# A change to a kernel

A Trainium2 kernel in raw Bass. Each change is traced through the code before it is run; then its result is given, and at the end why.

## The inputs

The reference program's inputs, by name, type and shape:

~~~text
L0_attn_x: float32 [8, 512, 128]
L0_attn_w_qkv: float32 [384, 128]
L0_attn_b_qkv: float32 [384]
L0_attn_w_out: float32 [128, 128]
L0_attn_b_out: float32 [128]
L0_ffn_w_gate: float32 [352, 128]
L0_ffn_w_up: float32 [352, 128]
L0_ffn_w_down: float32 [128, 352]
L1_attn_slope_rate: float32 [8, 1, 1]
L1_attn_qkvu_w: float32 [512, 128]
L1_attn_qkvu_b: float32 [512]
L1_attn_out_w: float32 [128, 128]
L1_attn_out_b: float32 [128]
L1_attn_theta: float32 [8, 1, 16]
L1_ffn_w_gate: float32 [352, 128]
L1_ffn_w_up: float32 [352, 128]
L1_ffn_w_down: float32 [128, 352]
L2_attn_Wq: float32 [128, 128]
L2_attn_Wk: float32 [128, 128]
L2_attn_Wv: float32 [128, 128]
L2_attn_Wo: float32 [128, 128]
L2_attn_pek: float32 [257, 8]
L2_attn_pev: float32 [257, 8]
L2_ffn_wqkv: float32 [2, 128, 1536]
L2_ffn_q_scale: float32 [2, 64]
L2_ffn_k_scale: float32 [2, 64]
L2_ffn_wo: float32 [2, 512, 128]
L2_ffn_ln_g: float32 [2, 128]
L2_ffn_ln_b: float32 [2, 128]
L2_ffn_w1: float32 [2, 128, 682]
L2_ffn_b1: float32 [2, 682]
L2_ffn_w2: float32 [2, 341, 128]
L2_ffn_b2: float32 [2, 128]
L3_attn_wq: float32 [128, 128]
L3_attn_bq: float32 [128]
L3_attn_wu: float32 [128, 128]
L3_attn_bu: float32 [128]
L3_ffn_router_w: float32 [8, 128]
L3_ffn_w1: float32 [8, 128, 512]
L3_ffn_w2: float32 [8, 512, 128]
~~~

## The kernel

This version passes the check below. Parts that the changes do not touch are left out, as marked.

~~~python
from contextlib import ExitStack
import numpy as np
import concourse.bass as bass
from concourse import mybir
F32 = mybir.dt.float32
BF16 = mybir.dt.bfloat16
I32 = mybir.dt.int32
U32 = mybir.dt.uint32
ALU = mybir.AluOpType
ACT = mybir.ActivationFunctionType
AX = mybir.AxisListType
P = 128
B, S, D = 8, 512, 128
NT = B * S // P
TB = S // P
H = 16
# ... lines 17 to 104 left out
def layernorm_stage(nc, stage, X, XN, XNT, ident):
    with Scope(nc, stage) as s:
# ... lines 107 to 115 left out
        def _(dve):
# ... lines 117 to 119 left out
            dve.tensor_tensor(mean[:], st[:, :, 1], st[:, :, 4], ALU.add)
            dve.tensor_tensor(t1[:], st[:, :, 1], st[:, :, 4], ALU.subtract)
            dve.tensor_tensor(var[:], st[:, :, 2], st[:, :, 5], ALU.add)
# ... lines 123 to 125 left out
            dve.tensor_scalar(var[:], var[:], 1.0 / D, LN_EPS, ALU.mult, ALU.add)
            dve.drain()
            dve.scalar_tensor_tensor(var[:], t1[:], 0.25, var[:], ALU.mult, ALU.add).then_inc(var_ready, 1)
# ... lines 129 to 135 left out
            dve.tensor_scalar(t1[:], t1[:], -0.5, 1.5, ALU.mult, ALU.add)
# ... lines 137 to 151 left out
        def _(act):
            act.wait_ge(var_ready, 1)
            act.activation(rstd[:], var[:], ACT.Sqrt).then_inc(sd_ready, 1)
            act.sem_inc(xt_copied, 1)
# ... lines 156 to 161 left out
        def _(pool):
            pool.sem_inc(xn_copied, 1)
# ... lines 164 to 169 left out
        def _(pe):
            pe.sem_inc(xt_ready, 1)
# ... lines 172 to 190 left out
def transpose_weights(nc, stage, ident, jobs):
    n = len(jobs)
    with Scope(nc, stage) as s:
# ... lines 194 to 196 left out
        turned, copied = s.sem("turned"), s.sem("copied")
        block = s.block()
        @block.sync
        def _(sp):
            for i, (src, dst) in enumerate(jobs):
                if i >= 2:
                    sp.wait_ge(turned, i - 1)
# ... lines 204 to 206 left out
        def _(pe):
            for i, (src, dst) in enumerate(jobs):
# ... lines 209 to 212 left out
                pe.transpose(pt[0:b, i % 2, 0:a], ring[0:a, i % 2, 0:b], ident[0:a, 0:a]).then_inc(turned, 1)
        @block.scalar
        def _(act):
            for i, (src, dst) in enumerate(jobs):
                a, b = src.shape
                act.wait_ge(turned, i + 1)
                act.activation(dst, pt[0:b, i % 2, 0:a], ACT.Copy).then_inc(copied, 1)
def softmax_heads(nc, stage, ident, qd3, kd3, out_d, mode, masks=None, extra=None, vall=None, skew=None):
# ... lines 221 to 224 left out
    with Scope(nc, stage) as s:
# ... lines 226 to 242 left out
        scores_ready, max_ready, probs_ready = s.sem("scores_ready"), s.sem("max_ready"), s.sem("probs_ready")
# ... lines 244 to 273 left out
        def _(sp):
# ... lines 275 to 295 left out
            def load_bias(hd, h):
                sp.wait_ge(rel_stored[h], 16 * visits(hd))
                sp.sem_inc(sp_passed, 1)
                if not (isinstance(hd, int) and hd < 4):
                    sp.wait_ge(max_ready, 4 * (hd - 3))
# ... lines 301 to 310 left out
            def load_band(hd, h, visit):
                sp.wait_ge(band_stored[h], 16 * (visit + 1))
                sp.sem_inc(sp_passed, 1)
# ... lines 314 to 349 left out
        def _(pool):
# ... lines 351 to 356 left out
            pool.sem_inc(init_done, 1)
# ... lines 358 to 499 left out
        def _(dve):
            def quad(b, u, prev):
                sl = u % 2
                qd = 4 * b + u
                for n in range(16):
# ... lines 505 to 507 left out
                    if skew is not None:
# ... lines 509 to 514 left out
                        else:
                            dve.sem_inc(dve_passed, 1)
                        win = s_ps[:, n % 4, w - ww:w]
                        dve.tensor_tensor_reduce(win, win, BIAS[:, h, j, 2 * P - ww:2 * P], 1.0,
                                                 far_max[:, n:n + 1] if w > ww else -3.0e38, ALU.add, ALU.max, nmax[:, n:n + 1])
                        dve.drain()
                        dve.tensor_scalar(nmax[:, n:n + 1], nmax[:, n:n + 1], -1.0, None, ALU.mult).then_inc(max_ready, 1)
# ... lines 522 to 526 left out
                    else:
                        dve.tensor_reduce(nmax[:, n:n + 1], s_ps[:, n % 4, 0:width(n % 4)], AX.X, ALU.max,
                                          negate=True).then_inc(max_ready, 1)
# ... lines 530 to 544 left out
        def _(act):
# ... lines 546 to 548 left out
            def quad(b, u, prev):
# ... lines 550 to 557 left out
                for n in range(16):
                    N = 16 * qd + n
                    w = width(n % 4)
                    act.wait_ge(max_ready, N + 1)
# ... lines 562 to 602 left out
def project_out(nc, stage, X, out_d, w, bias, ones_row, full):
    with Scope(nc, stage) as s:
# ... lines 605 to 608 left out
        normed, y_ready, added = s.sem("normed"), s.sem("y_ready"), s.sem("added")
# ... lines 610 to 632 left out
        def _(dve):
            dve.sem_inc(added, 1)
# ... lines 635 to 639 left out
            with dve.Fori(0, B // 2) as i:
                for u in range(2):
                    norm(2 * i + u, u, i)
                for u in range(2):
                    b = 2 * i + u
                    dve.wait_ge(y_ready, 2 + b)
                    dve.tensor_tensor(X[:, ds(4 * b, TB), :].rearrange("p a f -> p (a f)"), y_ps[:, u, :],
                                      X[:, ds(4 * b, TB), :].rearrange("p a f -> p (a f)"), ALU.add).then_inc(added, 1)
        @block.tensor
        def _(pe):
            pe.sem_inc(y_ready, 1)
            with pe.Fori(0, B // 2) as i:
                for u in range(2):
                    b = 2 * i + u
                    pe.wait_ge(normed, b + 1)
                    pe.wait_ge(added, 1 + 2 * i)
# ... lines 656 to 743 left out
def turned_attention(nc, stage, X, qd3, kd3, od, rd, w, bias, ident_bf, full, scale=1.0, vall=None, fixed=None,
# ... lines 745 to 747 left out
    with Scope(nc, stage) as s:
# ... lines 749 to 762 left out
        scores_ready, max_ready, hilo = s.sem("scores_ready"), s.sem("max_ready"), s.sem("hilo")
# ... lines 764 to 772 left out
        normed, y_ready, added = s.sem("normed"), s.sem("y_ready"), s.sem("added")
# ... lines 774 to 798 left out
        def freed(kind, k):
            return {"s": max_ready, "m": mt_copied, "v": vr_ready, "y": added}[kind], k + 1
# ... lines 801 to 891 left out
        def _(pool):
            pool.wait_ge(bias_loaded, 16)
            pool.tensor_tensor(X[:], X[:], bass.AP(BIAS[:].tensor, BIAS[:].offset, [list(BIAS[:].ap[0]), [0, NT], [1, D]]), ALU.add).then_inc(biased, 1)
# ... lines 895 to 1020 left out
        def _(dve):
# ... lines 1022 to 1026 left out
            for t in range(-LEAD, END):
                a = t + LEAD
                if a < STEPS:
# ... lines 1030 to 1032 left out
                    dve.tensor_reduce(NM[:, T % 2, j, p, :], s_ps[:, ring["s", a] % 2, :, 0:width(j)], AX.X, ALU.max,
                                      negate=True).then_inc(max_ready, 1)
# ... lines 1035 to 1046 left out
                if y is not None:
# ... lines 1048 to 1051 left out
                    dve.tensor_tensor(x, s_ps[:, ring["y", y] % 2, 0, 0:2 * P], x, ALU.add).then_inc(added, 1)
# ... lines 1053 to 1089 left out
def bcast(ap, n):
    return bass.AP(ap.tensor, ap.offset, [list(d) for d in ap.ap] + [[0, n]])
# ... lines 1092 to 1095 left out
def fp4(dve, x, q, sc, inv, t, m):
# ... lines 1097 to 1107 left out
    dve.tensor_tensor(blocks(t), blocks(x), bcast(inv, FP4_BLOCK), ALU.mult)
# ... lines 1109 to 1113 left out
    dve.tensor_tensor(t, t, m, ALU.add)
# ... lines 1115 to 1117 left out
    return dve.tensor_tensor(blocks(q), blocks(t), bcast(sc, FP4_BLOCK), ALU.mult)
CH = [(0, P), (P, P), (2 * P, FF - 2 * P)]
def fp4_weights(nc, stage, ident, w_gate, w_up, w_down, WGU, WD):
    with Scope(nc, stage) as s:
# ... lines 1122 to 1125 left out
        loaded, rounded, turned, copied = s.sem("loaded"), s.sem("rounded"), s.sem("turned"), s.sem("copied")
# ... lines 1127 to 1143 left out
        def _(pe):
            for k, (i, c0, n, r, dst) in enumerate(turns):
# ... lines 1146 to 1148 left out
                pe.transpose(pt[0:n, k % 2, 0:r], raw[0:r, i, c0:c0 + n], ident[0:r, 0:r]).then_inc(turned, 1)
        @block.scalar
        def _(act):
            for k, (i, c0, n, r, dst) in enumerate(turns):
                act.wait_ge(turned, k + 1)
                act.activation(dst, pt[0:n, k % 2, 0:r], ACT.Copy).then_inc(copied, 1)
def fp4_ffn(nc, stage, X, XN, ident, WGU, WD):
    NBX, NBH = S // FP4_BLOCK, TB * FF // FP4_BLOCK
    with Scope(nc, stage) as s:
# ... lines 1158 to 1169 left out
        def _(dve):
# ... lines 1171 to 1174 left out
            dve.sem_inc(y_added, 1)
            round_x(0)
            def batch(b, more):
# ... lines 1178 to 1188 left out
                dve.tensor_tensor(xs, y_ps[:], xs, ALU.add).then_inc(y_added, 1)
# ... lines 1190 to 1236 left out
def newton_rstd(dve, rstd, var, t):
# ... lines 1238 to 1241 left out
    dve.tensor_scalar(t, t, -0.5, 1.5, ALU.mult, ALU.add)
    dve.drain()
    return dve.tensor_tensor(rstd, rstd, t, ALU.mult)
def linear_attention(nc, stage, X, XNT, ident, c, slope, theta, bias, out_bias, WT, WO):
    with Scope(nc, stage) as s:
# ... lines 1247 to 1271 left out
        names = ("loaded", "tables_a", "tables_b", "tables_c", "qk_ready", "silu_done", "feat_ready", "vu_ready", "vu_copied", "kt_ready",
                 "kt_copied", "st_ready", "cb_ready", "e_ready", "ed_ready", "o_ready", "ob_ready",
                 "uo_ready", "ut_ready", "ut_copied", "y_ready", "y_copied", "ms_ready", "sd_ready")
        (loaded, tables_a, tables_b, tables_c, qk_ready, silu_done, feat_ready, vu_ready, vu_copied, kt_ready, kt_copied, st_ready,
         cb_ready, e_ready, ed_ready, o_ready, ob_ready, uo_ready, ut_ready, ut_copied, y_ready,
# ... lines 1277 to 1282 left out
        def _(sp):
# ... lines 1284 to 1297 left out
            sp.sem_inc(tables_a, 1)
# ... lines 1299 to 1304 left out
        def _(dve):
# ... lines 1306 to 1314 left out
            dve.tensor_scalar(kk[:], ang[:], float(1 / (2 * np.pi)), c["quarter"][:, 0:1], ALU.mult, ALU.add)
            dve.drain()
            dve.tensor_scalar(kk[:], kk[:], ROUND, None, ALU.add)
# ... lines 1318 to 1320 left out
            for part in TWO_PI:
                dve.scalar_tensor_tensor(ang[:], kk[:], -part, ang[:], ALU.mult, ALU.add)
                dve.drain()
            dve.tensor_scalar(ang[:], ang[:], c["quarter"][:, 1:2], None, ALU.add)
# ... lines 1325 to 1327 left out
            dve.sem_inc(tables_b, 1)
            dve.wait_ge(tables_c, 1)
            with dve.Fori(0, B) as b:
# ... lines 1331 to 1338 left out
                for g in range(2):
                    dve.tensor_tensor(CB[:, g, 0:3, :], CB[:, g, 0:3, :], vu_ps[:, g, 192:384].rearrange("p (j d) -> p j d", d=64), ALU.add)
# ... lines 1341 to 1354 left out
                dve.tensor_reduce(MS[:, ds(4 * b, TB)], OB[:].rearrange("p (j f) -> p j f", j=TB), AX.X, ALU.add)
# ... lines 1356 to 1358 left out
            dve.tensor_scalar(MS[:], MS[:], 1.0 / D, 1e-6, ALU.mult, ALU.add).then_inc(ms_ready, 1)
# ... lines 1360 to 1365 left out
            dve.tensor_tensor(X[:], X[:], bt, ALU.add)
            dve.drain()
            with dve.Fori(0, NT) as t:
                xs = X[:, ds(t, 1), :].rearrange("p a f -> p (a f)")
                dve.scalar_tensor_tensor(xs, YP[:, ds(t, 1), :].rearrange("p a f -> p (a f)"), RT[:, ds(t, 1)], xs,
                                         ALU.mult, ALU.add)
        @block.scalar
        def _(act):
# ... lines 1374 to 1379 left out
            with act.Fori(0, B) as b:
# ... lines 1381 to 1390 left out
                act.wait_ge(o_ready, b + 1)
# ... lines 1392 to 1397 left out
        def _(pe):
            pe.wait_ge(tables_b, 1)
            pe.sem_inc(vu_ready, 1)
            def batch(i, u):
# ... lines 1402 to 1443 left out
                last.then_inc(o_ready, 1)
# ... lines 1445 to 1456 left out
def relative_tables(nc, stage, ident, pek, pev, skew_base, skew_d, rel_k, rel_v):
    with Scope(nc, stage) as s:
# ... lines 1459 to 1464 left out
        loaded, less_far, turned, split, stored, stacked = (
            s.sem(n) for n in ("loaded", "less_far", "turned", "split", "stored", "stacked"))
# ... lines 1467 to 1485 left out
        def _(dve):
# ... lines 1487 to 1492 left out
            dve.sem_inc(less_far, 1)
            dve.wait_ge(turned, 1)
# ... lines 1495 to 1498 left out
        def _(pe):
            pe.wait_ge(less_far, 1)
            pe.transpose(pt[0:HD, 0:P], near[:, 0, :], ident[:]).then_inc(turned, 1)
# ... lines 1502 to 1507 left out
def route(nc, stage, XNT, routerT, c, COEF):
    with Scope(nc, stage) as s:
# ... lines 1510 to 1527 left out
        def _(pe):
            pe.sem_inc(logits_ready, 1)
# ... lines 1530 to 1542 left out
        def _(act):
            act.sem_inc(logits_copied, 1)
# ... lines 1545 to 1552 left out
        def _(dve):
# ... lines 1554 to 1562 left out
            dve.tensor_tensor(E1[:], L[:], bcast(m[:], NE), ALU.subtract).then_inc(shifted, 1)
            dve.wait_ge(exped, 1)
            step(dve.tensor_reduce(m[:], E1[:], AX.X, ALU.add))
            step(dve.reciprocal(m[:], m[:]))
            step(dve.tensor_tensor(E1[:], E1[:], bcast(m[:], NE), ALU.mult))
            for k, v in enumerate((v1, v2)):
                step(dve.tensor_reduce(v[:], E1[:], AX.X, ALU.max))
                step(dve.tensor_tensor(T1[:], E1[:], bcast(v[:], NE), ALU.is_equal))
                step(dve.tensor_tensor(T1[:], T1[:], iota, ALU.mult))
                step(dve.tensor_reduce(idx[:], T1[:], AX.X, ALU.min))
                dve.tensor_tensor(OHs[k][:], iota, bcast(idx[:], NE), ALU.is_equal).then_inc(onehot_ready, 1)
                dve.drain()
                if k == 0:
                    step(dve.scalar_tensor_tensor(E1[:], OHs[0][:], -2.0, E1[:], ALU.mult, ALU.add))
            step(dve.tensor_tensor(gs[:], v1[:], v2[:], ALU.add))
            step(dve.reciprocal(gs[:], gs[:]))
            for k, v in enumerate((v1, v2)):
# ... lines 1580 to 1582 left out
                step(dve.tensor_tensor_scan(pre[:].rearrange("p e t -> p (e t)"), keep_scan[:].rearrange("p e t -> p (e t)"),
                                            tot[:].rearrange("p e t -> p (e t)"), 0.0, ALU.mult, ALU.add))
                step(dve.tensor_tensor(CUM[:], c_ps[:, k, 0:NT * NE].rearrange("p (t e) -> p t e", e=NE),
                                       pre[:].rearrange("p e t -> p t e"), ALU.add))
                step(dve.tensor_tensor(CUM[:], CUM[:], OHs[k][:], ALU.mult))
                step(dve.tensor_reduce(pos[:], CUM[:], AX.X, ALU.add))
# ... lines 1589 to 1591 left out
                step(dve.tensor_tensor(T1[:], OHs[k][:], bcast(pos[:], NE), ALU.mult))
                step(dve.tensor_tensor(COEF[:], COEF[:], T1[:], ALU.add))
def experts(nc, stage, X, XNT, COEF, W1, W2):
    NF = EF // P
    with Scope(nc, stage) as s:
# ... lines 1597 to 1624 left out
            batch(0)
            with pe.Fori(1, B) as b:
                batch(b)
        @block.scalar
        def _(act):
            def batch(b):
                for e in range(NE):
                    n = NE * b + e
                    if not (isinstance(b, int) and n < 2):
                        act.wait_ge(y_ready, n - 1)
                    for f in range(NF):
                        act.wait_ge(h_ready, NF * n + f + 1)
                        act.activation(HT[:, e % 2, f, :], h_ps[:, f, :], ACT.Gelu).then_inc(h_gelu, 1)
            batch(0)
            with act.Fori(1, B) as b:
                batch(b)
        @block.vector
        def _(dve):
            cf = COEF[:].rearrange("p t e -> p (t e)")
            with dve.Fori(0, B) as b:
                for e in range(NE):
                    dve.wait_ge(y_ready, NE * b + e + 1)
                    for j in range(TB):
                        xs = X[:, ds(4 * b + j, 1), :].rearrange("p a f -> p (a f)")
                        last = dve.scalar_tensor_tensor(xs, y_ps[:, e % 2, j * P:(j + 1) * P], cf[:, ds((4 * b + j) * NE + e, 1)], xs,
                                                        ALU.mult, ALU.add)
                    last.then_inc(y_added, 1)
                    dve.drain()
LOCH = 8
LHID = 341
LINNER = LOCH * 64
# ... lines 1656 to 1662 stand in the diff
END = PERIOD * (NV - 1) + FEED + 7
RSQRT = float(0x5F3759DF)
def rsqrt_seed(dve, y, x):
    dve.tensor_scalar(y.bitcast(I32), x.bitcast(I32), 1, None, ALU.logical_shift_right)
    dve.drain()
    return dve.tensor_scalar(y.bitcast(I32), y.bitcast(I32), -1.0, RSQRT, ALU.mult, ALU.add)
def rsqrt_steps(eng, y, x, t):
    for _ in range(3):
        eng.tensor_tensor(t, y, y, ALU.mult)
        eng.drain()
        eng.tensor_tensor(t, t, x, ALU.mult)
        eng.drain()
        eng.tensor_scalar(t, t, -0.5, 1.5, ALU.mult, ALU.add)
        eng.drain()
        last = eng.tensor_tensor(y, y, t, ALU.mult)
        eng.drain()
    return last
def local_network(nc, stage, X, XNT, YT, ident, c, w):
    with Scope(nc, stage) as s:
        WQKV, WO = s.sb("WQKV", [P, 2, 3 * LINNER]), s.sb("WO", [P, 2, 4, P])
        W1, W2 = s.sb("W1", [P, 2, 2 * LHID]), s.sb("W2", [P, 2, 3, P])
        B1, B2, GB = s.sb("B1", [P, 2, 2, 3]), s.sb("B2", [P, 2]), s.sb("GB", [P, 2, 2])
        TAB = c["TAB"]
        centre, ones, mean_of = s.sb("centre", [P, P]), s.sb("ones", [P, P]), s.sb("mean_of", [P, 1])
        HT = s.sb("HT", [P, S])
        SQ, T2 = s.sb("SQ", [P, 2, LINNER]), s.sb("T2", [P, 2, LINNER])
        QK = s.sb("QK", [P, TB, 2, LINNER])
        V = s.sb("V", [P, 2, TB, 2, LINNER])
        NRM, RN, NT1 = s.sb("NRM", [P, TB, 2, LOCH]), s.sb("RN", [P, TB, 2, LOCH]), s.sb("NT1", [P, TB, 2, LOCH])
        QT, KT = s.sb("QT", [P, 4, S]), s.sb("KT", [P, 4, LQ + S])
        MX, SM = s.sb("MX", [P, 2, LOCH]), s.sb("SM", [P, 2, LOCH])
        PB, PT = s.sb("PB", [P, 2, LOCH, P]), s.sb("PT", [P, 2, LOCH, P])
        OT, Y2 = s.sb("OT", [P, 4, S]), s.sb("Y2", [P, S])
        H2, VE, H2N = s.sb("H2", [P, S]), s.sb("VE", [P, S]), s.sb("H2N", [P, S])
        VAR, RS, TN, DIAG = s.sb("VAR", [P, TB]), s.sb("RS", [P, TB]), s.sb("TN", [P, TB]), s.sb("DIAG", [P, TB, P])
# ... lines 1698 to 1704 stand in the diff
        m = {n: s.sem(n) for n in names}
        v_shifted = [s.sem("v_shifted0"), s.sem("v_shifted1")]
        block = s.block()
        def heads(a):
            return a.rearrange("p (h d) -> p h d", h=LOCH)
        def over_heads(a, lo, n):
            return bass.AP(a.tensor, a.offset + lo, [list(a.ap[0]), [0, LOCH], [1, n]])
        def at(t, d):
            v = (t - d) // PERIOD
            return v if (t - d) % PERIOD == 0 and 0 <= v < NV else None
        def stream(v):
            cols = slice(v % B * S, (v % B + 1) * S)
            return XNT[:, cols] if v < B else YT[:, cols]
        where = {}
        def freed(kind, v, a=0, i=0):
            n = 2 * (TB * v + a) + i + 1
            return {"q": (m["turned"], n), "v": (m["v_copied"], TB * v + a + 1), "t": (m["qkt_copied"], n),
                    "s": (m["probs_ready"], TB * v + a + 1), "pa": (m["pt_act"], TB * v + a + 1),
                    "pd": (m["pt_dve"], TB * v + a + 1), "o": (m["o_copied"], TB * v + a + 1), "w": (m["y2_ready"], v + 1),
                    "ce": (m["hn_ready"], v + 1), "var": (m["vseed_ready"], v + 1), "rs": (m["rs_copied"], v + 1),
                    "gate": (m["gelu_ready"], 3 * v + a + 1), "up": (m["fh_ready"], 3 * v + a + 1),
                    "f": (m["y_done"], v + 1), "x": (m["x_done"], v - B + 1)}[kind]
        @block.tensor
        def _(pe):
            holder, until = {}, [0] * 8
            def take(n, t, *key):
                bank = min(range(0, 8, n), key=lambda k: max(until[k:k + n]))
                for k in range(bank, bank + n):
                    if k in holder:
                        pe.wait_ge(*freed(*holder[k]))
                    holder[k], until[k] = key, t
                where[key] = bank
                return ps[:, bank, :] if n == 1 else ps[:, bank:bank + 2, :]
            def scores(v, j, t):
                both = take(2, t + 1, "s", v, j)
                pe.wait_ge(m["qkt_copied"], 2 * (TB * v + j) + 2)
# ... lines 1741 to 1749 left out
                last.then_inc(m["s_ready"], 1)
            def turn_probs(v, j, t):
                n = TB * v + j
                halves = take(1, t + 1, "pa", v, j), take(1, t + 1, "pd", v, j)
# ... lines 1754 to 1757 left out
            def attend(v, j, t):
                n = TB * v + j
                out = take(1, t + 1, "o", v, j)
                if j == 0:
                    pe.wait_ge(v_shifted[v % 2], 32 * (v // 2 + 1))
                pe.wait_ge(m["pt_act"], n + 1)
                pe.wait_ge(m["pt_dve"], n + 1)
                for q in range(4):
                    for blk in range(2):
                        for par in range(2):
                            h = 2 * q + par
                            last = pe.matmul(out[64 * par:64 * par + 64, q * P + LQ * blk:q * P + LQ * blk + LQ],
                                             V[:, v % 2, j, 1 - blk, 64 * h:64 * h + 64], PT[:, j % 2, 4 * par + q, LQ * blk:LQ * blk + LQ],
                                             start=True, stop=True)
                last.then_inc(m["o_ready"], 1)
            def project(v, j, i, t):
                out = take(1, t + 1, "v", v, j) if i == 2 else take(1, t + 1, "q", v, j, i)
                if j == 0 and i == 0:
                    pe.wait_ge(m["ht_ready"], v + 1)
                pe.matmul(out, HT[:, j * P:(j + 1) * P], WQKV[:, v // B, i * LINNER:(i + 1) * LINNER], start=True, stop=True).then_inc(m["q_ready"], 1)
            def turn_qk(v, j, i, t):
                out = take(1, t + 1, "t", v, j, i)
                pe.wait_ge(m["qk_scaled"], 2 * (TB * v + j) + i + 1)
                for q in range(4):
                    last = pe.transpose(out[:, q * P:(q + 1) * P], QK[:, j, i, q * P:(q + 1) * P], ident[:])
                last.then_inc(m["qkt_ready"], 1)
            pe.wait_ge(m["weights_in"], 1)
            pe.wait_ge(m["zeros_made"], 1)
            for n in range(2):
                for i in range(2):
                    for k, (c0, r) in enumerate(LCHUNKS):
                        last = pe.matmul(ps[0:r, 0, 6 * n + 3 * i + k:6 * n + 3 * i + k + 1], W1[:, n, i * LHID + c0:i * LHID + c0 + r], GB[:, n, 1:2],
                                         start=True, stop=True)
            last.then_inc(m["shift_ready"], 1)
# ... lines 1792 to 1799 stand in the diff
                    v = at(t, ATTEND + 4 * j)
                    if v is not None:
                        scores(v, j, t)
                    v = at(t, ATTEND + 3 + 4 * j)
                    if v is not None:
                        turn_probs(v, j, t)
# ... lines 1806 to 1816 stand in the diff
                    pe.wait_ge(m["o_copied"], TB * (v + 1))
                    for q in range(4):
                        last = pe.matmul(out, WO[:, v // B, q, :], OT[:, q, :], start=(q == 0), stop=(q == 3))
# ... lines 1820 to 1826 stand in the diff
                if v is not None:
                    out = take(1, t + 1, "var", v)
                    pe.wait_ge(m["cs_ready"], v + 1)
                    for j in range(TB):
                        last = pe.matmul(out[:, j:j + 1], VE[:, j * P:(j + 1) * P], mean_of[:], start=True, stop=True)
                    last.then_inc(m["var_ready"], 1)
                v = at(t, NORM + 5)
                if v is not None:
                    out = take(1, t + 1, "rs", v)
                    pe.wait_ge(m["diag_ready"], v + 1)
                    pe.matmul(out, ones[:], DIAG[:].rearrange("p j f -> p (j f)"), start=True, stop=True).then_inc(m["rs_ready"], 1)
                for step, kind in ((FEED, "gate"), (FEED + 1, "up")):
                    v = at(t, step)
                    if v is not None:
                        pe.wait_ge(m["hn_ready"], v + 1)
                        for k, (c0, n) in enumerate(LCHUNKS):
                            out = take(1, t + 1, kind, v, k)
                            cols = (LHID if kind == "gate" else 0) + c0
                            pe.matmul(out[0:n], W1[:, v // B, cols:cols + n], H2N[:], start=True, stop=True).then_inc(m[f"{kind}_ready"], 1)
                v = at(t, FEED + 3)
                if v is not None:
                    out = take(1, t + 1, "f", v)
                    pe.wait_ge(m["fh_ready"], 3 * (v + 1))
                    for k, (c0, n) in enumerate(LCHUNKS):
                        last = pe.matmul(out, W2[0:n, v // B, k, :], FH[0:n, k, :], start=(k == 0), stop=(k == 2))
                    last.then_inc(m["f_ready"], 1)
                v = at(t, FEED + 5)
                if v is not None and v >= B:
                    out = take(1, t + 1, "x", v)
                    pe.wait_ge(m["y_done"], v + 1)
                    for j in range(TB):
                        last = pe.transpose(out[:, j * P:(j + 1) * P], Y2[:, j * P:(j + 1) * P], ident[:])
                    last.then_inc(m["yt_ready"], 1)
        @block.sync
        def _(sp):
            loads = []
            for n in range(2):
                loads += [(WQKV[:, n, :], w["wqkv"][n]), (WO[:, n], w["wo"][n].rearrange("(c p) f -> p c f", p=P)), (W1[:, n, :], w["w1"][n]),
                          (B2[:, n:n + 1], column(w["b2"][n])), (GB[:, n, 0:1], column(w["ln_g"][n])), (GB[:, n, 1:2], column(w["ln_b"][n]))]
                for k, (c0, r) in enumerate(LCHUNKS):
                    loads += [(W2[0:r, n, k, :], w["w2"][n][c0:c0 + r, :])]
                    for i in range(2):
                        loads += [(B1[0:r, n, i, k:k + 1], column(w["b1"][n][i * LHID + c0:i * LHID + c0 + r]))]
            for dst, src in loads:
                sp.dma_start(dst, src).then_inc(m["loaded"], 16)
            sp.wait_ge(m["loaded"], 16 * len(loads))
# ... lines 1873 to 1879 stand in the diff
                        sp.wait_ge(m["o_ready"], TB * (v - 1))
                    sp.dma_start(V[64:P, v % 2, :, 1, :], V[0:64, v % 2, :, 0, :]).then_inc(v_shifted[v % 2], 16)
                    sp.dma_start(V[0:64, v % 2, 1:TB, 1, :], V[64:P, v % 2, 0:TB - 1, 0, :]).then_inc(v_shifted[v % 2], 16)
        @block.gpsimd
        def _(pool):
            pool.memset(HT[:], 0.0)
            pool.memset(KT[:], 0.0)
            pool.memset(H2[:], 0.0)
            pool.memset(V[0:64, :, 0, 1, :], 0.0)
            pool.memset(mean_of[:], 1.0 / D)
            pool.memset(ones[:], 1.0)
            pool.tensor_scalar(centre[:], ident[:], -1.0 / D, None, ALU.add)
            pool.drain()
            pool.sem_inc(m["zeros_made"], 1)
            pool.drain()
            for t in range(END):
                v = at(t, 0)
                if v is not None:
                    if v >= 1:
                        pool.wait_ge(m["q_ready"], 12 * v)
                    if v >= B:
                        pool.wait_ge(m["y_done"], v - B + 1)
                    y = stream(v)
                    pool.tensor_copy(HT[0:64, :], y[0:64, :])
                    pool.tensor_copy(HT[64:P, 1:S], y[64:P, 0:S - 1]).then_inc(m["ht_ready"], 1)
# ... lines 1905 to 1925 stand in the diff
                    pool.wait_ge(m["y2_ready"], v + 1)
                    if v >= 1:
                        pool.wait_ge(m["ce_ready"], v)
                    pool.tensor_copy(H2[0:64, :], Y2[0:64, :])
                    pool.tensor_copy(H2[64:P, 1:S], Y2[64:P, 0:S - 1]).then_inc(m["h2_ready"], 1)
                    pool.drain()
                v = at(t, NORM + 4)
                if v is not None:
                    pool.wait_ge(m["vseed_ready"], v + 1)
                    rsqrt_steps(pool, RS[:], VAR[:], TN[:])
                    if v >= 1:
                        pool.wait_ge(m["rs_ready"], v)
                    each = bass.AP(ident[:].tensor, ident[:].offset, [list(ident[:].ap[0]), [0, TB], [1, P]])
                    pool.tensor_tensor(DIAG[:], each, bcast(RS[:], P), ALU.mult).then_inc(m["diag_ready"], 1)
                    pool.drain()
        @block.vector
        def _(dve):
            dve.wait_ge(m["weights_in"], 1)
            dve.wait_ge(m["shift_ready"], 1)
            for k, (c0, n) in enumerate(LCHUNKS):
                b = B1[0:n].rearrange("p n i k -> p (n i) k")[:, :, k]
                dve.tensor_tensor(b, b, ps[0:n, 0, 0:12].rearrange("p (a k) -> p a k", k=3)[:, :, k], ALU.add)
            for n in range(2):
                last = dve.tensor_scalar(W1[:, n, :], W1[:, n, :], GB[:, n, 0:1], None, ALU.mult)
            dve.drain()
            dve.sem_inc(m["gain_in"], 1)
# ... lines 1952 to 1958 stand in the diff
                            dve.wait_ge(m["sq_ready"], n + 1)
                            if v >= 1:
                                dve.wait_ge(m["qkt_ready"], 2 * (TB * (v - 1) + j) + i + 1)
                            dve.tensor_tensor(heads(QK[:, j, i, :]), heads(raw), over_heads(TAB[:, v // B, i, 0, j, :], 0, 64), ALU.mult)
                            if n >= 2:
                                dve.wait_ge(m["added"], n - 1)
                            for half in range(2):
                                o, r = 32 * half, 32 - 32 * half
# ... lines 1967 to 1974 stand in the diff
                    if v is not None:
                        dve.wait_ge(m["probs_ready"], TB * v + j + 1)
                        dve.reciprocal(SM[:, j % 2, :], SM[:, j % 2, :])
                        dve.drain()
                        dve.tensor_tensor(PB[:, j % 2, :, :], PB[:, j % 2, :, :], bcast(SM[:, j % 2, :], P), ALU.mult).then_inc(m["normed"], 1)
                    v = at(t, ATTEND + 4 + 4 * j)
                    if v is not None:
                        n = TB * v + j
                        dve.wait_ge(m["pt_ready"], n + 1)
                        if n >= 2:
                            dve.wait_ge(m["o_ready"], n - 1)
                        dve.tensor_copy(PT[:, j % 2, 4:8, :], ps[:, where["pd", v, j], :].rearrange("p (q t) -> p q t", q=4)).then_inc(m["pt_dve"], 1)
                    v = at(t, ATTEND + 4 * j)
                    if v is not None:
                        dve.wait_ge(m["s_ready"], TB * v + j + 1)
# ... lines 1990 to 2003 stand in the diff
                    if v >= B + 1:
                        dve.wait_ge(m["yt_ready"], v - B)
                    dve.tensor_tensor(Y2[:], ps[:, where["w", v], :], stream(v), ALU.add).then_inc(m["y2_ready"], 1)
                v = at(t, NORM + 3)
                if v is not None:
                    dve.wait_ge(m["var_ready"], v + 1)
                    if v >= 1:
                        dve.wait_ge(m["diag_ready"], v)
                    dve.tensor_scalar(VAR[:], ps[:, where["var", v], 0:TB], 1e-5, None, ALU.add)
                    dve.drain()
                    rsqrt_seed(dve, RS[:], VAR[:]).then_inc(m["vseed_ready"], 1)
                v = at(t, NORM + 6)
                if v is not None:
                    dve.wait_ge(m["rs_copied"], v + 1)
                    dve.tensor_tensor(H2N[:], ps[:, where["ce", v], :], H2N[:], ALU.mult).then_inc(m["hn_ready"], 1)
                v = at(t, FEED + 2)
                if v is not None:
                    for k, (c0, n) in enumerate(LCHUNKS):
                        dve.wait_ge(m["gelu_ready"], 3 * v + k + 1)
                        dve.wait_ge(m["up_ready"], 3 * v + k + 1)
                        if v >= 1 and k == 0:
                            dve.wait_ge(m["f_ready"], v)
                        dve.scalar_tensor_tensor(FH[0:n, k, :], ps[0:n, where["up", v, k], :], B1[0:n, v // B, 0, k:k + 1], GE[0:n, k, :],
                                                 ALU.add, ALU.mult).then_inc(m["fh_ready"], 1)
                v = at(t, FEED + 4)
                if v is not None:
                    dve.wait_ge(m["f_ready"], v + 1)
                    if v < B:
                        to = YT[:, v * S:(v + 1) * S]
                    else:
                        dve.wait_ge(m["h2_ready"], v + 1)
                        to = Y2[:]
                    dve.scalar_tensor_tensor(to, ps[:, where["f", v], :], B2[:, v // B:v // B + 1], Y2[:], ALU.add, ALU.add).then_inc(m["y_done"], 1)
                v = at(t, FEED + 6)
                if v is not None and v >= B:
                    dve.wait_ge(m["yt_ready"], v - B + 1)
                    x = X[:, TB * (v - B):TB * (v - B + 1), :].rearrange("p j f -> p (j f)")
                    dve.tensor_tensor(x, ps[:, where["x", v], :], x, ALU.add).then_inc(m["x_done"], 1)
            dve.drain()
        @block.scalar
        def _(act):
            act.wait_ge(m["weights_in"], 1)
            act.wait_ge(m["zeros_made"], 1)
            act.wait_ge(m["gain_in"], 1)
# ... lines 2048 to 2054 stand in the diff
                            if n >= 2:
                                act.wait_ge(m["reduced"], n - 1)
                            act.activation(SQ[:, i, :], ps[:, where["q", v, j, i], :], ACT.Square).then_inc(m["sq_ready"], 1)
                for j in range(TB):
                    v = at(t, ATTEND + 4 + 4 * j)
                    if v is not None:
                        n = TB * v + j
                        act.wait_ge(m["pt_ready"], n + 1)
                        if n >= 2:
                            act.wait_ge(m["o_ready"], n - 1)
                        act.activation(PT[:, j % 2, 0:4, :], ps[:, where["pa", v, j], :].rearrange("p (q t) -> p q t", q=4), ACT.Copy).then_inc(m["pt_act"], 1)
                    v = at(t, ATTEND + 6 + 4 * j)
                    if v is not None:
                        n = TB * v + j
                        act.wait_ge(m["o_ready"], n + 1)
                        if v >= 1 and j == 0:
                            act.wait_ge(m["wo_ready"], v)
# ... lines 2072 to 2087 stand in the diff
                                act.wait_ge(m["s_ready"], TB * (v - 1) + min(j + 1, TB - 1) + 1)
                            dst = KT[:, :, LQ + j * P:LQ + (j + 1) * P] if i else QT[:, :, j * P:(j + 1) * P]
                            act.activation(dst, ps[:, where["t", v, j, i], :].rearrange("p (q t) -> p q t", q=4), ACT.Copy).then_inc(m["qkt_copied"], 1)
                for j in range(TB):
                    v = at(t, ATTEND + 1 + 4 * j)
                    if v is not None:
                        n = TB * v + j
                        act.wait_ge(m["max_ready"], n + 1)
                        if n >= 2:
                            act.wait_ge(m["pt_ready"], n - 1)
                        for h in range(LOCH):
                            last = act.activation(PB[:, j % 2, h, :], ps[:, where["s", v, j] + h // 4, (h % 4) * P:(h % 4 + 1) * P],
                                                  ACT.Exp, bias=MX[:, j % 2, h:h + 1], accum_out=SM[:, j % 2, h:h + 1])
                        last.then_inc(m["probs_ready"], 1)
                v = at(t, NORM + 1)
                if v is not None:
                    act.wait_ge(m["ce_ready"], v + 1)
                    if v >= 1:
                        act.wait_ge(m["var_ready"], v)
                    act.activation(VE[:], ps[:, where["ce", v], :], ACT.Square).then_inc(m["cs_ready"], 1)
                v = at(t, NORM + 6)
                if v is not None:
                    act.wait_ge(m["rs_ready"], v + 1)
                    if v >= 1:
                        act.wait_ge(m["up_ready"], 3 * v)
                    act.activation(H2N[:], ps[:, where["rs", v], :], ACT.Copy).then_inc(m["rs_copied"], 1)
                v = at(t, FEED + 1)
                if v is not None:
                    if v >= 1:
                        act.wait_ge(m["fh_ready"], 3 * v)
                    for k, (c0, n) in enumerate(LCHUNKS):
                        act.wait_ge(m["gate_ready"], 3 * v + k + 1)
# ... lines 2120 to 2253 left out
def network(nc, i, cst, out):
    with Scope(nc, "net") as s:
        X, XN, XNT = s.sb("X", [P, NT, P]), s.sb("XN", [P, NT, P]), s.sb("XNT", [P, B * S])
        ident = s.sb("ident", [P, P])
        turned = (nc.dram_tensor("query_rows_d", (B, KR6, H * S), BF16).ap(),
                  nc.dram_tensor("key_rows_d", (B, KR6, H * S), BF16).ap(),
                  nc.dram_tensor("heads_d", (B, H, HD + 1, S), F32).ap(), nc.dram_tensor("inverse_sums_d", (B, H, S), F32).ap())
        load_all(nc, [(X[:], token_tiles(i["L0_attn"]["x"])), (ident[:], cst["ident"])], "load")
        layernorm_stage(nc, "n0", X, XN, XNT, ident)
        causal_attention(nc, X, XNT, ident, cst, turned, i["L0_attn"])
# ... lines 2264 to 2269 left out
        relative_attention(nc, X, XN, XNT, ident, cst, turned, i["L2_attn"])
        layernorm_stage(nc, "n3", X, XN, XNT, ident)
        reshaped_attention(nc, X, XNT, ident, cst, turned, i["L3_attn"])
# ... lines 2273 to 2302 left out
~~~

## The check

Each version is built for the chip and then run in the instruction-level simulator with its race detector on. The run must end, and the outputs must be finite and agree with the reference within bounds. A version can fail by a data race, a semaphore race, a deadlock, NaN or inf, wrong values, a read of memory that it has not written, or a refusal by the build. The simulator fills memory that was never written with NaN and refuses most reads of bytes that still belong to an earlier tile. The race detector takes semaphore waits and drains, with what follows from them, as order. Queue order serves between TensorE's matmuls and transposes, except in the row-tile case below; on another engine it does not order a compute instruction's write after an earlier compute instruction's read, whatever the distance. It also counts as data races, when nothing orders them, two engines on one PSUM bank and 32-partition quadrant, reads included; two matmuls from different row tiles of one tiling mode into one bank and quadrant; and two Pool instructions in which different Q7 cores both read or both write the same 16 partitions, the cores being counted from each operand's start partition. A wait on an engine's compute instruction covers its earlier compute instructions. Most reads of SBUF or PSUM bytes last written under another tensor's name are refused, padding included.

## Change 1, to the kernel above

~~~diff
--- before.py
+++ after.py
@@ -1656,7 +1656,7 @@
 LCHUNKS = [(0, P), (P, P), (2 * P, LHID - 2 * P)]
 NV = 2 * B
 PERIOD = 16
-PROJECT, TURN, ATTEND = 1, 16, 18
+PROJECT, SCALE, ATTEND = 1, 17, 21
 OUT = ATTEND + 6 + 4 * (TB - 1) + 1
 NORM = OUT + 3
 FEED = NORM + 7
@@ -1698,7 +1698,7 @@
         GE, FH = s.sb("GE", [P, 3, S]), s.sb("FH", [P, 3, S])
         ps = s.ps("ps", [P, 8, S])
         names = ("loaded", "weights_in", "zeros_made", "gain_in", "shift_ready", "shift_in", "ht_ready", "q_ready", "sq_ready", "v_copied",
-                 "turned", "reduced", "added", "seed_ready", "rn_ready", "qk_scaled", "qkt_ready", "qkt_copied", "s_ready", "max_ready",
+                 "turned", "reduced", "added", "rn_ready", "qk_scaled", "qkt_ready", "qkt_copied", "s_ready", "max_ready",
                  "probs_ready", "normed", "pt_ready", "pt_act", "pt_dve", "o_ready", "o_copied", "wo_ready", "y2_ready", "h2_ready",
                  "ce_ready", "cs_ready", "var_ready", "vseed_ready", "diag_ready", "rs_ready", "rs_copied", "hn_ready", "gate_ready", "gelu_ready",
                  "up_ready", "fh_ready", "f_ready", "y_done", "yt_ready", "x_done")
@@ -1792,8 +1792,13 @@
             pe.wait_ge(m["gain_in"], 1)
             for t in range(END):
                 for j in range(TB):
+                    for i in range(2):
+                        v = at(t, SCALE + 1 + 4 * j + i)
+                        if v is not None:
+                            turn_qk(v, j, i, t)
+                for j in range(TB):
                     for i in range(3):
-                        v = at(t, PROJECT + 3 * j + i)
+                        v = at(t, PROJECT + 4 * j + i)
                         if v is not None:
                             project(v, j, i, t)
                 for j in range(TB):
@@ -1806,11 +1811,6 @@
                     v = at(t, ATTEND + 5 + 4 * j)
                     if v is not None:
                         attend(v, j, t)
-                for j in range(TB):
-                    v = at(t, TURN + j)
-                    if v is not None:
-                        turn_qk(v, j, 0, t)
-                        turn_qk(v, j, 1, t)
                 v = at(t, OUT)
                 if v is not None:
                     out = take(1, t + 1, "w", v)
@@ -1820,7 +1820,7 @@
                     last.then_inc(m["wo_ready"], 1)
                 v = at(t, NORM)
                 if v is not None:
-                    out = take(1, t + 6, "ce", v)
+                    out = take(1, t + 7, "ce", v)
                     pe.wait_ge(m["h2_ready"], v + 1)
                     pe.matmul(out, centre[:], H2[:], start=True, stop=True).then_inc(m["ce_ready"], 1)
                 v = at(t, NORM + 2)
@@ -1873,7 +1873,7 @@
             sp.sem_inc(m["weights_in"], 1)
             sp.wait_ge(m["zeros_made"], 1)
             for t in range(END):
-                v = at(t, PROJECT + 13)
+                v = at(t, PROJECT + 16)
                 if v is not None:
                     sp.wait_ge(m["v_copied"], TB * (v + 1))
                     if v >= 2:
@@ -1905,21 +1905,19 @@
                     pool.drain()
                 for j in range(TB):
                     for i in range(2):
-                        v = at(t, PROJECT + 3 * j + i + 2)
+                        v = at(t, PROJECT + 4 * j + i + 2)
                         if v is not None:
                             pool.wait_ge(m["turned"], 2 * (TB * v + j) + i + 1)
                             pool.tensor_tensor(QK[:, j, i, :], QK[:, j, i, :], T2[:, i, :], ALU.add).then_inc(m["added"], 1)
                             pool.drain()
-                v = at(t, TURN - 2)
-                if v is not None:
-                    pool.wait_ge(m["seed_ready"], v + 1)
-                    rsqrt_steps(pool, RN[:], NRM[:], NT1[:]).then_inc(m["rn_ready"], 1)
                 for j in range(TB):
-                    v = at(t, TURN - 1 + j)
-                    if v is not None:
-                        for i in range(2):
-                            last = pool.tensor_tensor(heads(QK[:, j, i, :]), heads(QK[:, j, i, :]), bcast(RN[:, j, i, :], 64), ALU.mult)
-                            last.then_inc(m["qk_scaled"], 1)
+                    for i in range(2):
+                        v = at(t, SCALE + 4 * j + i)
+                        if v is not None:
+                            if j == 0 and i == 0:
+                                pool.wait_ge(m["rn_ready"], v + 1)
+                            pool.tensor_tensor(heads(QK[:, j, i, :]), heads(QK[:, j, i, :]), bcast(RN[:, j, i, :], 64), ALU.mult
+                                               ).then_inc(m["qk_scaled"], 1)
                             pool.drain()
                 v = at(t, NORM - 1)
                 if v is not None:
@@ -1952,7 +1950,7 @@
             for t in range(END):
                 for j in range(TB):
                     for i in range(2):
-                        v = at(t, PROJECT + 3 * j + i + 1)
+                        v = at(t, PROJECT + 4 * j + i + 1)
                         if v is not None:
                             n = 2 * (TB * v + j) + i
                             raw = ps[:, where["q", v, j, i], :]
@@ -1967,8 +1965,6 @@
                                 last = dve.tensor_tensor(heads(T2[:, i, :])[:, :, o:o + 32], heads(raw)[:, :, r:r + 32],
                                                          over_heads(TAB[:, v // B, i, 1, j, :], o, 32), ALU.mult)
                             last.then_inc(m["turned"], 1)
-                            if v >= 1 and n % (2 * TB) == 0:
-                                dve.wait_ge(m["rn_ready"], v)
                             dve.tensor_reduce(NRM[:, j, i, :], heads(SQ[:, i, :]), AX.X, ALU.add).then_inc(m["reduced"], 1)
                 for j in range(TB):
                     v = at(t, ATTEND + 2 + 4 * j)
@@ -1990,14 +1986,23 @@
                         bank = where["s", v, j]
                         dve.tensor_reduce(MX[:, j % 2, :], ps[:, bank:bank + 2, :].rearrange("p a (h k) -> p (a h) k", h=4), AX.X, ALU.max,
                                           negate=True).then_inc(m["max_ready"], 1)
-                v = at(t, TURN - 2)
+                v = at(t, SCALE - 1)
                 if v is not None:
                     dve.drain()
                     dve.tensor_scalar(NRM[:], NRM[:], 1e-24, None, ALU.max)
                     dve.drain()
                     if v >= 1:
                         dve.wait_ge(m["qk_scaled"], 2 * TB * v)
-                    rsqrt_seed(dve, RN[:], NRM[:]).then_inc(m["seed_ready"], 1)
+                    rsqrt_seed(dve, RN[:], NRM[:])
+                    dve.drain()
+                    for n in range(3):
+                        dve.tensor_tensor(NT1[:], RN[:], RN[:], ALU.mult)
+                        dve.drain()
+                        dve.scalar_tensor_tensor(NT1[:], NT1[:], -0.5, NRM[:], ALU.mult, ALU.mult)
+                        dve.drain()
+                        last = dve.scalar_tensor_tensor(RN[:], NT1[:], 1.5, RN[:], ALU.add, ALU.mult)
+                        dve.drain()
+                    dve.sem_inc(m["rn_ready"], 1)
                 v = at(t, OUT + 1)
                 if v is not None:
                     dve.wait_ge(m["wo_ready"], v + 1)
@@ -2048,7 +2053,7 @@
             for t in range(END):
                 for j in range(TB):
                     for i in range(2):
-                        v = at(t, PROJECT + 3 * j + i + 1)
+                        v = at(t, PROJECT + 4 * j + i + 1)
                         if v is not None:
                             n = 2 * (TB * v + j) + i
                             act.wait_ge(m["q_ready"], 12 * v + 3 * j + i + 1)
@@ -2072,16 +2077,16 @@
                         act.activation(OT[:, :, j * P:(j + 1) * P], ps[:, where["o", v, j], :].rearrange("p (q t) -> p q t", q=4), ACT.Copy
                                        ).then_inc(m["o_copied"], 1)
                 for j in range(TB):
-                    v = at(t, PROJECT + 3 * j + 3)
+                    v = at(t, PROJECT + 4 * j + 3)
                     if v is not None:
                         act.wait_ge(m["q_ready"], 12 * v + 3 * j + 3)
                         if v >= 2:
-                            act.wait_ge(m["o_ready"], TB * (v - 1))
+                            act.wait_ge(m["o_ready"], TB * (v - 2) + j + 1)
                             act.wait_ge(v_shifted[v % 2], 32 * (v // 2))
                         act.activation(V[:, v % 2, j, 0, :], ps[:, where["v", v, j], :], ACT.Copy).then_inc(m["v_copied"], 1)
-                    v = at(t, TURN + 1 + j)
-                    if v is not None:
-                        for i in range(2):
+                    for i in range(2):
+                        v = at(t, SCALE + 2 + 4 * j + i)
+                        if v is not None:
                             n = 2 * (TB * v + j) + i
                             act.wait_ge(m["qkt_ready"], n + 1)
                             if v >= 1:
~~~

### Trace

1. Hunks in order.
- Constants: PROJECT=1, SCALE=17, ATTEND=21; with TB=4 this gives OUT=40, NORM=43, FEED=50, END=297.
- names: `seed_ready` goes.
- PE: turns move to the head of a step, one (j,i) per step at 18+4j+i; projects at 1+4j+i.
- PE: old turn block removed; "ce" holds its bank until t+7.
- SP: V shift at 17.
- Pool: adds at 3+4j+i; the rsqrt goes; scaling at 17+4j+i behind `rn_ready`.
- DVE: QK work at 2+4j+i; the wait on `rn_ready` before the NRM reduce goes; whole rsqrt at 16, then `sem_inc(m["rn_ready"], 1)`.
- ACT: Square at 2+4j+i; V copy at 4+4j with a looser `o_ready`; QT/KT copy at 19+4j+i.

2. New DVE arithmetic. `NT1 = RN*RN`, then `(NT1*-0.5)*NRM`, then `(NT1+1.5)*RN`. That is y(1.5-0.5xy²), three times, as `rsqrt_steps` does. At the floor x=1e-24, y is near 1e12 and y² near 1e24, both finite in fp32. Operands are SBUF tensors with immediate scalars on VectorE, all starting at partition 0. RN is written by `rsqrt_seed`, followed by `dve.drain()`; NT1 is written before it is read, with a drain after each instruction. The Trainium skill's VectorE page warns that its implicit flush does not make a same-engine read-after-write safe; here explicit drains stand between every pair.

3. Does the removed wait expose NRM? The removed `dve.wait_ge(m["rn_ready"], v)` protected Pool's reads of NRM. Pool does not read NRM now. NRM's last read is the first `scalar_tensor_tensor` of the third round, drained at t=16; the next batch's first reduce is at t=18 on the same engine. The last reduce of batch 0 is at t=15, and the block opens with `dve.drain()`.

4. RN across engines. DVE rewrites RN at t=32 for v=1 after `wait_ge(m["qk_scaled"], 2 * TB * v)`, value 8. Pool's eight increments of batch 0 fall at 17,18,21,22,25,26,29,30. Forward, `rn_ready` rises after a drain, and Pool's first scale waits v+1; the other seven follow that wait in Pool's queue. For v=15 the values are 120 and 16. One engine increments each semaphore.

5. QK. Pool adds (0,0) at t=3 and scales it at 17, with `pool.drain()` after each. PE turns it at 18 after `qk_scaled` 1. DVE overwrites it for v=1 at t=18 only after `qkt_ready` 1. Since PE had waited for Pool's scale, that covers Pool too. Pool's v=1 add at 19 waits `turned` 9. T2 and SQ keep `added` n-1 and `reduced` n-1.

6. The looser V wait. `V[:, v % 2, j, 0, :]` was read by `attend(v-2, j)`, which touches only index j in both shift slots. Its completion is `o_ready` 4(v-2)+j+1, exactly the new value: for v=2, j=0 it is 1. The shift DMAs also read that slot; `v_shifted` 32*(v//2) covers both of batch v-2's, fully counted. Slot 1 is still rewritten only after `o_ready` 4(v-1). That closes the access.

7. QT/KT. Copies are at 19,20,23,24,27,28,31,32; scores at 21,25,29,33 wait `qkt_copied` 2(4v+j)+2, so increments arrive in (j,i) order. Overwriting waits `s_ready` 4(v-1)+min(j+1,3)+1. The line between `if v >= 1:` and its predecessor is printed, and the body depth still matches.

8. Can a bank wait deadlock? `take` picks the least `until` and waits `freed`. The danger is a release that follows, on its engine, a wait for the very PE work being blocked. Among the cases that need care, in residues mod 16:
- r=2: DVE's QK work releases a q bank only after this step's turn.
- r=5 and r=9: DVE's max precedes the later j's "pd" copy (r=5) and y2's release of "w" (r=9).
- r=1: DVE's max precedes `hn_ready`, which frees "ce".

9. Allocation by hand. t=1..15 gives until = [12,14,15,16,7,8,10,11]. At 17 q takes bank 4; at 18 the turn takes bank 5 and q bank 6; at 21 scores take 2-3. Onward:
- t=40: pa, pd, w take 2, 3, 7; until [39,39,41,41,39,40,40,41].
- t=41: q takes 0, scores take 4-5 (max 40), not w.
- t=43: ce takes 0, until 50.
- t=48: pa 3, pd 6, rs 4.
- t=49: q takes 5; pair maxima are 50,49,50,49, so scores take 2-3 and wait pa, which ACT frees at 49 without needing scores. With the old t+6, ce's pair would have tied at 49; t+7 excludes it.
- t=50: turn 7, q 1, o 4, gates 6, 0, 2. Bank 0 waits `hn_ready`, already awaited; bank 2 waits ACT's Exp.
- t=51: turn 3, v 5, up 0,1,2. These wait the gelus of banks 0 and 2, and the q of bank 1, whose DVE work needs the turn already issued at 51.

10. Steady state. At t=56, pa, pd, w take 1, 2, 7; at 57 scores take 4-5. At t=65 scores take 0-1 (max 64); at 66 the turn takes 5, while q(65) is in 4. The array after t=72 equals that after t=56 plus 16, so it repeats until "x" starts at t=183. With x in bank 1: pa 2, pd 7, w 3, q 4, scores 0-1, again off w. Later in that pattern ce is 0, r=1 scores take 4-5, and r=2 gates take 7, 0, 3, after the turn. The next period returns to the same array.

11. r=5 generally: only pa, pd and q were taken recently, at most three pairs, and ce is done, so an older pair exists. In the tail no projects remain after t=255; pa, pd and w cover at most three pairs at r=9.

12. PSUM collisions. Each reuse waits `freed`. The q bank is read by ACT, then by DVE after `sq_ready`; `turned` follows both. The ce bank is read by ACT at NORM+1 and by DVE only after `rs_copied`, later in ACT's queue. No pair is left unordered.

13. Remaining chains. SP's shift at 17 follows V's last copy at 16, and attend starts at 26. HT is rewritten at t=16 after `q_ready` 12, whose last project is at 15. OUT, NORM and FEED keep their spacing from ATTEND. The inner `n` of `range(3)` is reassigned before any later use. Lines left out show no use of `TURN` or `seed_ready` that could be judged.

14. Weighing. No unordered access, unwritten read or cyclic wait was found. The riskiest new access is ACT's earlier overwrite of V, closed by `act.wait_ge(m["o_ready"], TB * (v - 2) + j + 1)` with the `v_shifted` wait; the riskiest wait is the r=1 scores, closed by `t + 7` on "ce". The forecast is a pass, with residual doubt in the hand-run bank schedule.

Verdict before the run: it passes the check (chance of passing: 88 in 100).

### Result

The version passed the check. It also gave the right result on a Trainium2 chip.

## Why change 1 passed

A near version deadlocked:

~~~text
DeadlockException: Deadlock detected!
simulate(): machine quiescent with 42 timeline(s) still parked — deadlock:
  core 0 I-11199: parked on SemWait { wait: SyncWait { sync_type: semaphore, id: 116, ant_name: Some("f2_run_qkt_copied"), wait_mode: sem_ge_imm, wait_value: Some(10), wait_reg: None }, receive_overhead_ns: 29 }
  core 0 I-16021: parked on SemWait { wait: SyncWait { sync_type: semaphore, id: 109, ant_name: Some("f2_run_v_copied"), wait_mode: sem_ge_imm, wait_value: Some(12), wait_reg: None }, receive_overhead_ns: 0 }
[cut]
~~~

From that version to this one:

~~~diff
--- before.py
+++ after.py
@@ -1821,5 +1821,5 @@
                 v = at(t, NORM)
                 if v is not None:
-                    out = take(1, t + 6, "ce", v)
+                    out = take(1, t + 7, "ce", v)
                     pe.wait_ge(m["h2_ready"], v + 1)
                     pe.matmul(out, centre[:], H2[:], start=True, stop=True).then_inc(m["ce_ready"], 1)
@@ -2082,5 +2082,5 @@
                         act.wait_ge(m["q_ready"], 12 * v + 3 * j + 3)
                         if v >= 2:
-                            act.wait_ge(m["o_ready"], TB * (v - 1))
+                            act.wait_ge(m["o_ready"], TB * (v - 2) + j + 1)
                             act.wait_ge(v_shifted[v % 2], 32 * (v // 2))
                         act.activation(V[:, v % 2, j, 0, :], ps[:, where["v", v, j], :], ACT.Copy).then_inc(m["v_copied"], 1)
~~~

The V copy on ScalarE was the easiest place to break. `activation(V[:, v % 2, j, 0, :], ...)` for v=2, j=0 runs at t=36, while `attend(0, 3)` moved to t=38. The near version waited there for `o_ready` 4, the increment of `attend(0, 3)`; only 3 have come by t=37.

The message fits: PE is likely parked in `scores(1, 0)` at t=37 on `f2_run_qkt_copied` 10. That count is the (v=1, j=0, i=1) copy, which follows the blocked V copy in ACT's t=36 body. SP's `f2_run_v_copied` 12 is the shift of v=2. Past `scores`, `attend(0, 3)` would still need `pt_act` 4, ACT's t=37 work. The old kernel ran `attend(0, 3)` at 35, before the copy at 36.

`act.wait_ge(m["o_ready"], TB * (v - 2) + j + 1)` asks for 1 to 4 at t=36, 40, 44, 48, from attends at 26, 30, 34, 38. It still suffices for data, since `attend` reads only index j. The rule is the code's: an in-order engine must not wait for work that needs its own later instructions.

The other hunk guards a later cycle (traced by hand, not run): with `t + 6`, `scores(1, 3)` at t=49 would take banks 0-1 and wait `hn_ready`, which DVE raises after that same max.

The trace in hindsight. The forecast was right. Step 6 decided it for data: the new `o_ready` count is exactly the last reader of index j. The liveness of that wait was never traced. Step 8 looked only at bank waits, so the cycle the near version met, ACT's V copy against `attend(0, 3)`, went unexamined, although step 1's times were enough to find it.

Step 9 rightly found that `t + 7` keeps the t=49 scores off the "ce" bank; the near run stopped before that step and does not show it.

Step 13 partly rested on left-out lines about `TURN` and `seed_ready`; the build and run settle that, and the residual doubt about the bank schedule in the simulator.

To carry over. When a software pipeline's offsets move, place each cross-engine wait against the step at which its awaited increment is issued, and check that this increment needs nothing later on the waiting engine. Do this for data waits such as `o_ready` as well as for bank releases.
